# A change to a kernel

A Trainium2 kernel in Tile for eight cores. Each change is traced through the code before it is run; then its result is given, and at the end why.

## The inputs

From the reference program:

~~~python
kernel_name = 'mk_hybrid_d1_jaxref_r8_30f164'
~~~

The reference program's inputs, by name, type and shape, before any split over the cores:

~~~text
L0_attn_a_x: bfloat16 [8, 256, 128]
L0_attn_a_Qw: bfloat16 [128, 128]
L0_attn_a_Kw: bfloat16 [128, 128]
L0_attn_a_Vw: bfloat16 [128, 128]
L0_attn_b_W_DQ: bfloat16 [64, 8]
L0_attn_b_W_UQ: bfloat16 [8, 64]
L0_attn_b_W_DKV: bfloat16 [128, 8]
L0_attn_b_W_UKV: bfloat16 [16, 128]
L0_attn_b_W_QR: bfloat16 [64, 8]
L0_attn_b_W_KR: bfloat16 [64, 8]
L0_attn_b_W_O: bfloat16 [8, 8]
L0_attn_b_q_norm_w: bfloat16 [8]
L0_attn_b_k_norm_w: bfloat16 [8]
L0_ffn_ln1_g: bfloat16 [128]
L0_ffn_ln1_b: bfloat16 [128]
L0_ffn_ln2_g: bfloat16 [128]
L0_ffn_ln2_b: bfloat16 [128]
L0_ffn_wq: bfloat16 [128, 128]
L0_ffn_bq: bfloat16 [128]
L0_ffn_wk: bfloat16 [128, 128]
L0_ffn_bk: bfloat16 [128]
L0_ffn_wv: bfloat16 [128, 128]
L0_ffn_bv: bfloat16 [128]
L0_ffn_wo: bfloat16 [128, 128]
L0_ffn_bo: bfloat16 [128]
L0_ffn_gate_w: bfloat16 [128, 8]
L0_ffn_gate_b: bfloat16 [8]
L0_ffn_w1: bfloat16 [8, 128, 512]
L0_ffn_b1: bfloat16 [8, 512]
L0_ffn_w2: bfloat16 [8, 512, 128]
L0_ffn_b2: bfloat16 [8, 128]
~~~

## The kernel

This version passes the check below.

~~~python
from contextlib import nullcontext
import concourse.tile as tile
from concourse import bass, mybir
F32 = mybir.dt.float32
BF16 = mybir.dt.bfloat16
I32 = mybir.dt.int32
ALU = mybir.AluOpType
ACT = mybir.ActivationFunctionType
AX = mybir.AxisListType
EPS = 1e-5
WARM = 24
AHEAD = 3
POOL_MASKS = ((2, 3), (0, 1))
FIRST = ""
BUSY_START = 0
ACT_LN = (0, 0, 0, 0)
HELD = 2
BUSY_A = (0, 0)
BUSY_B = 2
BUSY_F = 14
DVE_EXPERTS = ((), ())
L_MIN, L_MAX = 1e-30, 1e30
def input_shard_spec():
    return {"L0_attn_a_x": (("core_a", "core_b", "hbm"), None, None)}
def kernel(tc, ins, outs):
    nc = tc.nc
    out = outs[0]
    I = {k.replace("L0_", ""): v for k, v in ins.items()}
    V, S, G, T = nc.vector, nc.scalar, nc.gpsimd, nc.tensor
    with (
        tc.tile_pool(name="const", bufs=1) as cp,
        tc.tile_pool(name="work", bufs=2) as wp,
        tc.tile_pool(name="psB", bufs=4, space=bass.MemoryType.PSUM) as pB,
        tc.tile_pool(name="psY", bufs=2, space=bass.MemoryType.PSUM) as pY,
        tc.tile_pool(name="pss", bufs=1, space=bass.MemoryType.PSUM) as pss,
    ):
        def ct(shape, name, dt=BF16):
            return cp.tile(shape, dt, name=name)
        def wt(shape, name, dt=F32, bufs=None):
            return wp.tile(shape, dt, name=name, tag=name, bufs=bufs)
        def ps_small(t, name, dt=F32):
            return pss.tile([128, 512 if dt == F32 else 1024], dt, name=name, tag="sm%d" % t)
        def ps_y(name):
            return pY.tile([128, 512], F32, name=name, tag="y")
        def ps_big(name):
            return pB.tile([128, 512], F32, name=name, tag="B")
        def row(ap):
            return ap.rearrange("(a f) -> a f", a=1)
        def col(ap):
            return ap.rearrange("(f a) -> f a", a=1)
        blk = tc.block(schedule_with_timeline_sim=True)
        blk.__enter__()
        ones = ct([128, 128], "ones")
        V.memset(ones[:], 1.0)
        ident = ct([128, 128], "ident")
        G.affine_select(out=ident[:], in_=ones[:], pattern=[[1, 128]], compare_op=ALU.is_equal, fill=0.0, base=0, channel_multiplier=-1)
        tri = ct([128, 128], "tri")
        G.affine_select(out=tri[:], in_=ones[:], pattern=[[1, 128]], compare_op=ALU.is_ge, fill=0.0, base=0, channel_multiplier=-1)
        mhalf = ct([128, 1], "mhalf", F32)
        V.memset(mhalf[:], -0.5)
        zer = ct([128, 128], "zer")
        V.memset(zer[:], 0.0)
        bpad = ct([128, 392], "bpad")
        V.memset(bpad[:], 0.0)
        b2row = ct([128, 1024], "b2row")
        sp, aq = nc.sync, nc.scalar
        xin = ct([128, 2, 128], "xin")
        sp.dma_start(out=xin[:], in_=I["attn_a_x"][0].rearrange("(j p) f -> p j f", p=128))
        qkvw = [ct([128, 128], "aw%d" % i) for i in range(3)]
        for i, n in enumerate(["Qw", "Kw", "Vw"]):
            (aq, sp, aq)[i].dma_start(out=qkvw[i][:], in_=I["attn_a_" + n][:, :])
        colb = ct([128, 4], "colb")
        def load_cols(ns):
            for i, n in ns:
                sp.dma_start(out=colb[:, i:i + 1], in_=col(I["ffn_" + n]))
        load_cols([(2, "ln2_g"), (3, "ln2_b"), (0, "ln1_g"), (1, "ln1_b")])
        fqkv = ct([128, 384], "fqkv")
        for i, n in enumerate(["wq", "wk", "wv"]):
            sp.dma_start(out=fqkv[:, i * 128:(i + 1) * 128], in_=I["ffn_" + n][:, :])
        for i, n in enumerate(["bq", "bk", "bv"]):
            sp.dma_start(out=bpad[0:1, i * 128:(i + 1) * 128], in_=row(I["ffn_" + n]))
        w1 = ct([128, 8, 512], "w1")
        for hh in range(2):
            sp.dma_start(out=w1[:, 4 * hh:4 * hh + 4, :], in_=I["ffn_w1"][4 * hh:4 * hh + 4].rearrange("e h f -> h e f"))
        bo_bc = ct([128, 128], "bo_bc")
        sp.dma_start(out=bo_bc[:], in_=row(I["ffn_bo"]).to_broadcast([128, 128]))
        b1_r = ct([1, 8, 512], "b1_r")
        sp.dma_start(out=b1_r[:], in_=I["ffn_b1"].rearrange("(a e) f -> a e f", a=1))
        small = {}
        for n, shape, src in [
            ("wdq", [64, 8], I["attn_b_W_DQ"][:, :]), ("wuq", [8, 64], I["attn_b_W_UQ"][:, :]),
            ("wdkv", [128, 8], I["attn_b_W_DKV"][:, :]), ("wuk", [8, 128], I["attn_b_W_UKV"][0:8, :]),
            ("wuv", [8, 128], I["attn_b_W_UKV"][8:16, :]), ("wqr", [64, 8], I["attn_b_W_QR"][:, :]),
            ("wkr", [64, 8], I["attn_b_W_KR"][:, :]), ("wob", [8, 8], I["attn_b_W_O"][:, :]),
        ]:
            small[n] = ct(shape, n)
            sp.dma_start(out=small[n][:], in_=src)
        nrm = ct([2, 8], "nrm")
        sp.dma_start(out=nrm[0:1, :], in_=row(I["attn_b_q_norm_w"]))
        sp.dma_start(out=nrm[1:2, :], in_=row(I["attn_b_k_norm_w"]))
        fwo = ct([128, 128], "fwo")
        sp.dma_start(out=fwo[:], in_=I["ffn_wo"][:, :])
        gw = ct([128, 8], "gw")
        sp.dma_start(out=gw[:], in_=I["ffn_gate_w"][:, :])
        sp.dma_start(out=bpad[0:1, 384:392], in_=row(I["ffn_gate_b"]))
        lsv = ct([128, 98], "lsv", F32)
        marks = {}
        def stats(x, t):
            st = wt([128, 6], "st%d" % t)
            mv = wt([128, 2], "mv%d" % t)
            V.bn_stats(out=st[:], in_=x)
            V.bn_aggr(out=mv[:], in_=st[:])
            return mv
        def rstd(mv, eps, t, act=False):
            if act:
                ln = wt([128, 1], "ln%d" % t)
                S.activation(out=ln[:], in_=mv[:, 1:2], func=ACT.Ln, bias=eps)
                r = wt([128, 1], "r%d" % t, bufs=4)
                S.activation(out=r[:], in_=ln[:], func=ACT.Exp, scale=-0.5)
                return r
            u = wt([128, 1], "u%d" % t, bufs=4)
            V.tensor_scalar(out=u[:], in0=mv[:, 1:2], scalar1=eps, scalar2=None, op0=ALU.add)
            r = wt([128, 1], "r%d" % t, bufs=4)
            G.tensor_tensor(out=r[:], in0=u[:], in1=mhalf[:], op=ALU.pow)
            return r
        def center_scale(dst, x, mv, r):
            marks["h"] = V.tensor_scalar(out=dst, in0=x, scalar1=mv[:, 0:1], scalar2=r[:], op0=ALU.subtract, op1=ALU.mult).ins
        def norm1(x, name, t, act):
            mv = stats(x, t)
            h = wt([128, 128], name + str(t), BF16)
            center_scale(h[:], x, mv, rstd(mv, EPS, t, act))
            return h
        def transpose_to(t, dst, h):
            p = ps_small(t, "pT", BF16)
            mark = T.transpose(p[:, 0:128], h, ident[:]).ins
            V.tensor_copy(dst, p[:, 0:128])
            return mark
        def safe_PT(t, pt_of, q, ks, scale, causal):
            n = 128 * len(ks)
            s = ps_big("ssafe")
            for i, kk in enumerate(ks):
                T.matmul(s[:, i * 128:(i + 1) * 128], q, kk, start=True, stop=True)
            sb = wt([128, 256], "ssb")
            V.tensor_copy(sb[:, 0:n], s[:, 0:n])
            if causal:
                V.tensor_add(sb[:, n - 128:n], sb[:, n - 128:n], trineg[:])
            m = wt([128, 1], "msafe")
            V.tensor_reduce(out=m[:], in_=sb[:, 0:n], axis=AX.X, op=ALU.max)
            nm = wt([128, 1], "nmsafe")
            V.tensor_scalar(out=nm[:], in0=m[:], scalar1=-scale, scalar2=None, op0=ALU.mult)
            P = wt([128, 256], "Psafe", BF16)
            S.activation(out=P[:, 0:n], in_=sb[:, 0:n], func=ACT.Exp, scale=scale, bias=nm[:])
            for i in range(len(ks)):
                transpose_to(t, pt_of(i), P[:, i * 128:(i + 1) * 128])
        def keep_busy(n, rhs):
            if n:
                p = ps_big("busy")
                for _ in range(n):
                    T.matmul(p[:, 0:128], zer[:], rhs, start=True, stop=True)
        def attn_a(x, safe):
            Va, QK, res = [], [], []
            sc = float(128 ** -0.5)
            for t in range(2):
                h = norm1(x[t], "ha", t, ACT_LN[0])
                hT = wt([128, 128], "hTa", BF16)
                transpose_to(t, hT[:], h[:])
                qp = ps_big("qp")
                for i in range(2):
                    T.matmul(qp[:, i * 128:(i + 1) * 128], qkvw[i][:], hT[:], start=True, stop=True)
                T.matmul(qp[:, 256:384], hT[:], qkvw[2][:], start=True, stop=True)
                keep_busy(0 if safe else BUSY_A[0], hT[:])
                qk = wt([128, 2, 128], "QKa", BF16)
                S.copy(qk[:], qp[:, 0:256].rearrange("p (i f) -> p i f", i=2))
                va = wt([128, 129], "Va", BF16)
                G.memset(va[:, 128:129], 1.0)
                V.tensor_copy(va[:, 0:128], qp[:, 256:384])
                Va.append(va)
                QK.append(qk)
                n = 128 * (t + 1)
                PT = wt([128, 256], "PTa", BF16)
                if safe:
                    safe_PT(t, lambda i: PT[:, i * 128:(i + 1) * 128], qk[:, 0, :], [QK[k][:, 1, :] for k in range(t + 1)], sc, True)
                else:
                    s = ps_small(t, "sa")
                    for k in range(t + 1):
                        T.matmul(s[:, k * 128:(k + 1) * 128], QK[k][:, 1, :], qk[:, 0, :], start=True, stop=True)
                    keep_busy(BUSY_A[1], qk[:, 1, :])
                    S.activation(out=PT[:, 0:n], in_=s[:, 0:n], func=ACT.Exp, scale=sc)
                    V.tensor_mul(PT[:, n - 128:n], PT[:, n - 128:n], tri[:])
                o = ps_y("oa")
                for k in range(t + 1):
                    T.matmul(o[:, 0:129], PT[:, k * 128:(k + 1) * 128], Va[k][:], start=(k == 0), stop=(k == t))
                x1 = wt([128, 128], "x1", bufs=4)
                l = lsv[:, t:t + 1]
                V.reciprocal(l, o[:, 128:129])
                V.scalar_tensor_tensor(out=x1[:], in0=o[:, 0:128], scalar=l, in1=x[t], op0=ALU.mult, op1=ALU.add)
                res.append(x1[:])
            return res
        class Heads:
            def __init__(self, st, causal, slot, safe, t, o=None):
                self.st, self.causal, self.slot, self.safe = st, causal, slot, safe
                self.banks = [list(range(i, 16, 4)) for i in range(4)]
                self.shift = 0.0 if causal else -40.0
                self.PT = wt([128, 2, 16, 128], "PT%d" % t, BF16)
                o = ps_y("o") if o is None else o
                T.matmul(o[:, 0:144], zer[:], mx4[:, 0:2, 0:72], start=True, stop=False, skip_group_check=True)
                self.o = o
                self.ov = o[:, 0:144].rearrange("p (h d) -> p h d", d=9)
                self.left = 0
            def blocks(self, todo, hold=None):
                PT = self.PT
                prev = None
                far = len(todo) > 4
                for slot, st, diag, b in todo:
                    s = ps_big("s")
                    if hold is not None and prev is not None and (self.causal or b >= 2):
                        with tc.issue_after(marks["bd"] if self.causal and b >= HELD else hold):
                            self.st["scores"](s, b, st)
                    else:
                        self.st["scores"](s, b, st)
                    d = PT[:, slot, 4 * b:4 * b + 4, :]
                    src = s[:].rearrange("p (j w) -> p j w", w=128)
                    with tc.issue_after(marks["rb"]) if hold is not None and self.causal and b >= HELD else nullcontext():
                        S.activation(out=d, in_=src, func=ACT.Exp, scale=float(8 ** -0.5), bias=self.shift)
                    if diag:
                        if b in POOL_MASKS[far]:
                            G.affine_select(out=d, in_=d, pattern=[[0, 4], [1, 128]], compare_op=ALU.is_ge, fill=0.0, base=0, channel_multiplier=-1)
                        else:
                            V.tensor_mul(d, d, tri[:].unsqueeze(1).to_broadcast([128, 4, 128]))
                    if prev is not None:
                        self.pv(*prev)
                        if self.causal and prev[0] == (1 if far else 0):
                            self.idle(BUSY_B)
                    prev = slot, (b,), st["V1"]
                self.pv(*prev)
            def idle(self, n):
                for _ in range(n):
                    T.matmul(self.o[:, 0:128], zer[:], mx4[:, 0, :], start=False, stop=False, skip_group_check=True)
            def safe_blocks(self, sts):
                for b, hs in enumerate(self.banks):
                    for i, h in enumerate(hs):
                        safe_PT(0, lambda k: self.PT[:, k, 4 * b + i, :], self.st["q"](h), [st["k"](h) for st in sts], float(8 ** -0.5), self.causal)
                for k, st in enumerate(sts):
                    self.pv(k, range(4), st["V1"])
            def pv(self, slot, bs, V1):
                for b in bs:
                    for i, h in enumerate(self.banks[b]):
                        T.matmul(self.ov[:, h, :], self.PT[:, slot, 4 * b + i, :], V1[:, h, :], start=False, stop=False, skip_group_check=True)
            def divided(self, dst):
                ov = self.ov
                l = lsv[:, self.slot:self.slot + 16]
                V.reciprocal(l, ov[:, :, 8])
                V.tensor_tensor(out=dst, in0=ov[:, :, 0:8], in1=l.unsqueeze(2).to_broadcast([128, 16, 8]), op=ALU.mult)
        def v1_of(p, t):
            v1 = wt([128, 16, 9], "v1%d" % t, BF16)
            G.memset(v1[:, :, 8:9], 1.0)
            V.tensor_copy(v1[:, :, 0:8], p.rearrange("p (h d) -> p h d", d=8))
            return v1
        hc = [[ct([128, 128], "hc%d%d" % (i, t)) for t in range(2)] for i in range(2)]
        for a in hc:
            for t_ in a:
                G.memset(t_[:, 0:1], 1.0)
        def masked_q(Q, t):
            Qm = wt([128, 4, 128], "Qm%d" % t, BF16)
            V.tensor_mul(Qm[:], Q[:].unsqueeze(1).to_broadcast([128, 4, 128]), mxg[:])
            return Qm
        def masked_k(K, t, Km=None):
            made = 0 if Km is None else 1
            Km = wt([128, 4, 128], "Km%d" % t, BF16) if Km is None else Km
            for js in (slice(0, 1), slice(1, 4))[made:]:
                n = js.stop - js.start
                V.tensor_mul(Km[:, js, :], K[:].unsqueeze(1).to_broadcast([128, n, 128]), mx4[:, js, :])
            return Km
        def masked_by_act(p, name, m, n=4):
            d = wt([128, 4, 128], name, BF16)
            for i in range(n):
                marks["K"] = S.activation(out=d[:, i, :], in_=p, func=ACT.Identity, scale=m[:, i:i + 1]).ins
            return d
        def masked(Qm, Km):
            def scores(s, b, keys):
                for g in range(4):
                    T.matmul(s[:, g * 128:(g + 1) * 128], keys["k"](b), Qm[:, g, :], start=True, stop=True)
            return (lambda h: Qm[:, h // 4, :]), (lambda h: Km[:, h % 4, :]), scores
        def fprep(x, t, C, on_act="", busy=0, act=False):
            st = {"x": x}
            mv = stats(x, t)
            r0 = rstd(mv, EPS * EPS / (1.0 + EPS), t, act)
            hn = hc[0][t]
            center_scale(hn[:, 1:128], x[:, 1:128], mv, r0)
            hT = wt([128, 128], "hT%d" % t, BF16)
            marks["pT"] = transpose_to(t, hT[:], hn[:])
            r1 = rstd(mv, EPS, t)
            z = wt([128, 128], "z%d" % t)
            G.tensor_scalar(out=z[:], in0=x, scalar1=mv[:, 0:1], scalar2=r1[:], op0=ALU.subtract, op1=ALU.mult)
            zb = wt([128, 128], "zb%d" % t)
            marks["z"] = G.tensor_tensor(out=zb[:], in0=z[:], in1=bo_bc[:], op=ALU.add).ins
            st["zb"] = zb
            qk = ps_small(t, "qk")
            W = C["Wqkv"]
            T.matmul(qk[:, 128:256], W[:, 128:256], hT[:], start=True, stop=True)
            T.matmul(qk[:, 0:128], W[:, 0:128], hT[:], start=True, stop=True)
            T.matmul(qk[:, 256:384], hT[:], W[:, 256:384], start=True, stop=True)
            keep_busy(busy, hT[:])
            def q_part():
                if "q" in on_act:
                    return masked_by_act(qk[:, 0:128], "Qm%d" % t, mgf)
                Q = wt([128, 128], "Q%d" % t, BF16)
                V.tensor_copy(Q[:], qk[:, 0:128])
                return masked_q(Q, t)
            def k_part():
                if "k" in on_act:
                    return masked_by_act(qk[:, 128:256], "Km%d" % t, m4f)
                Km = masked_by_act(qk[:, 128:256], "Km%d" % t, m4f, 1) if "1" in on_act else None
                K = wt([128, 128], "K%d" % t, BF16)
                marks["K"] = V.tensor_copy(K[:], qk[:, 128:256]).ins
                return masked_k(K, t, Km)
            if t:
                Km = k_part()
                Qm = q_part()
            else:
                Qm = q_part()
                Km = k_part()
            st["q"], st["k"], st["scores"] = masked(Qm, Km)
            st["V1"] = v1_of(qk[:, 256:384], t)
            return st
        def fheads(sts, slot, safe, C, setup=None, hold=None):
            ps = []
            for t in range(2):
                hd = Heads(sts[t], False, slot + 16 * t, safe, t)
                if safe:
                    hd.safe_blocks(sts)
                else:
                    for k in range(2):
                        hd.blocks([(k, sts[k], False, b) for b in range(4)], hold if not t and not k else None)
                ps.append(fpost(sts[t], hd, t, C))
                if t == 0 and setup is not None:
                    setup()
            return ps
        def fpost(st, hd, t, C):
            x = st["x"]
            on = wt([128, 16, 8], "on%d" % t, BF16)
            hd.divided(on[:])
            oT = wt([128, 128], "oT%d" % t, BF16)
            transpose_to(t, oT[:], on[:].rearrange("p h d -> p (h d)"))
            ap = ps_small(t, "ap")
            T.matmul(ap[:, 0:128], oT[:], fwo[:], start=True, stop=True)
            x2 = wt([128, 128], "x2%d" % t)
            V.tensor_add(x2[:], ap[:, 0:128], st["zb"][:])
            mv = stats(x2[:], t)
            h2 = hc[1][t]
            center_scale(h2[:, 1:128], x2[:, 1:128], mv, rstd(mv, EPS, t))
            acc = wt([128, 128], "acc0%d" % t)
            G.tensor_tensor(out=acc[:], in0=x, in1=x2[:], op=ALU.add)
            h2T = wt([128, 128], "h2T%d" % t, BF16)
            transpose_to(t, h2T[:], h2[:])
            lg = ps_small(t, "lg")
            T.matmul(lg[:, 0:8], h2T[:], C["gwh"][:], start=True, stop=False)
            T.matmul(lg[:, 0:8], h2T[:], C["gwl"][:], start=False, stop=True)
            mx = wt([128, 1], "mx%d" % t)
            V.tensor_reduce(out=mx[:], in_=lg[:, 0:8], axis=AX.X, op=ALU.max)
            eq = wt([128, 8], "eq%d" % t)
            V.scalar_tensor_tensor(out=eq[:], in0=lg[:, 0:8], scalar=mx[:], in1=wgt[:], op0=ALU.is_ge, op1=ALU.mult)
            mx2 = wt([128, 1], "mx2%d" % t)
            V.tensor_reduce(out=mx2[:], in_=eq[:], axis=AX.X, op=ALU.max)
            oh = wt([128, 8], "oh%d" % t)
            V.tensor_scalar(out=oh[:], in0=eq[:], scalar1=mx2[:], scalar2=None, op0=ALU.is_equal)
            return h2T, oh, acc, oT
        def moe(t, st, C, dst, warm=0, spare=True, last=False):
            h2T, oh, acc, oT = st
            w1s = C["w1s"]
            groups = ((0, 1, 2), (3, 4), (5, 6), (7,)) if last else ((0, 1, 2), (3, 4, 5), (6, 7))
            small_y = {5: t, 6: t, 7: 1 - t} if spare else {}
            mids, ys, sums = {}, {}, [acc]
            def first(ex):
                for exs in groups:
                    if ex == exs[0]:
                        y = ps_small(small_y[ex], "y6") if ex in small_y else ps_y("y")
                        n = 128 * len(exs)
                        T.matmul(y[:, 0:n], sel0[:], b2row[:, 128 * ex:128 * ex + n], start=True, stop=False, skip_group_check=True)
                        for i, e in enumerate(exs):
                            ys[e] = y[:, i * 128:(i + 1) * 128]
                mp = ps_big("mp")
                mid = mids[ex] = wt([128, 512], "mid", BF16, bufs=6)
                for c in range(4):
                    T.matmul(mp[:, c * 128:(c + 1) * 128], w1s[:, ex, c, :], h2T[:], start=True, stop=True)
                if ex in DVE_EXPERTS[t]:
                    V.tensor_scalar(out=mid[:], in0=mp[:], scalar1=0.0, scalar2=None, op0=ALU.max)
                else:
                    S.activation(out=mid[:], in_=mp[:], func=ACT.Relu)
            for ex in range(AHEAD):
                first(ex)
            for _ in range(warm):
                T.matmul(ys[0], zer[:], oT[:], start=False, stop=False, skip_group_check=True)
            for ex in range(8):
                if ex + AHEAD < 8:
                    first(ex + AHEAD)
                for c in range(4):
                    T.matmul(ys[ex], mids[ex][:, c * 128:(c + 1) * 128], w2[:, ex, c, :], start=False, stop=(c == 3), skip_group_check=True)
                for exs in groups:
                    if ex == exs[-1]:
                        for e in exs:
                            if e == 7:
                                m = wt([128, 128], "accm")
                                V.tensor_add(m[:], sums[0][:], sums[1][:])
                                V.scalar_tensor_tensor(out=dst, in0=ys[e], scalar=oh[:, e:e + 1], in1=m[:], op0=ALU.mult, op1=ALU.add)
                                continue
                            nacc = wt([128, 128], "acc", bufs=4)
                            if e == 1:
                                V.tensor_scalar(out=nacc[:], in0=ys[e], scalar1=oh[:, e:e + 1], scalar2=None, op0=ALU.mult)
                                sums.append(nacc)
                            else:
                                V.scalar_tensor_tensor(out=nacc[:], in0=ys[e], scalar=oh[:, e:e + 1], in1=sums[e % 2][:], op0=ALU.mult, op1=ALU.add)
                                sums[e % 2] = nacc
        def bnorm(x, t):
            h = norm1(x, "hb", t, ACT_LN[2] and t == 1)
            hT = wt([128, 128], "hTb%d" % t, BF16)
            transpose_to(t, hT[:], h[:])
            return hT
        def bprep(x, hT, t, B):
            qk = ps_small(t, "qkb")
            T.matmul(qk[:, 0:128], B["q"][:], hT[:], start=True, stop=True)
            marks["qkb"] = T.matmul(qk[:, 128:256], B["k"][:], hT[:], start=True, stop=True).ins
            o = ps_y("o")
            gv = o[:, 144:400]
            T.matmul(gv[:, 0:128], B["g"][:], hT[:], start=True, stop=True)
            T.matmul(gv[:, 128:256], hT[:], B["v"][:], start=True, stop=True)
            sq = wt([128, 256], "sq%d" % t, BF16)
            S.activation(out=sq[:], in_=qk[:, 0:256], func=ACT.Square)
            marks["bd"] = T.matmul(qk[:, 256:512], bd[:].rearrange("p h d -> p (h d)"), sq[:], start=True, stop=True).ins
            keep_busy((16, 0)[t], hT[:])
            rs = {}
            order = (("k", slice(384, 512)), ("q", slice(256, 384)))
            for n, c in order[::-1] if t else order:
                lr = wt([128, 128], "lr%d" % t + n)
                S.activation(out=lr[:], in_=qk[:, c], func=ACT.Ln, scale=0.125, bias=1.1920929e-07)
                rs[n] = wt([128, 128], "rb%d" % t + n)
                marks["rb"] = S.activation(out=rs[n][:], in_=lr[:], func=ACT.Exp, scale=-0.5).ins
            Kn = wt([128, 128], "Kn%d" % t)
            Q = wt([128, 128], "Qb%d" % t, BF16)
            def scaled(n, dst, c, w):
                V.scalar_tensor_tensor(out=dst[:], in0=qk[:, c], scalar=B["nw"][:, w:w + 1], in1=rs[n][:], op0=ALU.mult, op1=ALU.mult)
            both = (("k", Kn, slice(128, 256), 1), ("q", Q, slice(0, 128), 0))
            Ke = wt([128, 128], "Ke%d" % t, BF16)
            if t:
                scaled(*both[1])
                Qm = masked_q(Q, t)
                scaled(*both[0])
                V.tensor_add(Ke[:], gv[:, 0:128], Kn[:])
            else:
                scaled(*both[0])
                scaled(*both[1])
                V.tensor_add(Ke[:], gv[:, 0:128], Kn[:])
                Qm = masked_q(Q, t)
            q, k, scores = masked(Qm, masked_k(Ke, t))
            v1 = v1_of(gv[:, 128:256], t)
            return {"x": x, "o": o, "V1": v1, "q": q, "k": k, "scores": scores}
        def bheads(sts, t, slot, safe):
            hd = Heads(sts[t], True, slot + 16 * t, safe, t, sts[t]["o"])
            if safe:
                hd.safe_blocks(sts[:t + 1])
            else:
                todo = [(t, sts[t], True, b) for b in range(4)]
                if t:
                    far = [(0, sts[0], False, b) for b in range(4)]
                    todo = far[:2] + todo + far[2:]
                hd.blocks(todo, None if t else marks["qkb"])
            tmp = wt([128, 16, 8], "tmpb%d" % t)
            hd.divided(tmp[:])
            x1 = wt([128, 128], "x1%d" % t, bufs=4)
            V.tensor_add(x1[:], tmp[:].rearrange("p h d -> p (h d)"), sts[t]["x"])
            return x1[:]
        bd0 = ct([128, 16, 8], "bd0")
        bd = ct([128, 16, 8], "bd")
        msk4 = ct([128, 4], "msk4")
        mx4 = ct([128, 4, 128], "mx4")
        mg0 = ct([128, 4], "mg0")
        mskg = ct([128, 4], "mskg")
        m4f = ct([128, 4], "m4f", F32)
        mgf = ct([128, 4], "mgf", F32)
        mxg = ct([128, 4, 128], "mxg")
        wgt = ct([128, 8], "wgt", F32)
        sel0 = ct([128, 128], "sel0")
        w2 = ct([128, 8, 4, 128], "w2")
        def load_late():
            for h in range(2):
                G.memset(b2row[:, h * 512:(h + 1) * 512], 0.0)
            sp.dma_start(out=b2row[0:1, :], in_=I["ffn_b2"].rearrange("(a e) f -> a (e f)", a=1))
            for hh in range(2):
                sp.dma_start(out=w2[:, 4 * hh:4 * hh + 4], in_=I["ffn_w2"][4 * hh:4 * hh + 4].rearrange("e (c f) h -> f e c h", c=4))
        def setup_masks():
            G.affine_select(out=bd0[:], in_=ones[:].rearrange("p (h d) -> p h d", d=8), pattern=[[-8, 16], [0, 8]], compare_op=ALU.is_ge, fill=0.0, base=0, channel_multiplier=1)
            G.affine_select(out=bd[:], in_=bd0[:], pattern=[[8, 16], [0, 8]], compare_op=ALU.is_ge, fill=0.0, base=7, channel_multiplier=-1)
            with nc.allow_low_precision("sums of zeros and one one"):
                V.tensor_reduce(out=msk4[:], in_=bd[:, :, 0].rearrange("p (g j) -> p j g", j=4), axis=AX.X, op=ALU.add)
            G.affine_select(out=mg0[:], in_=ones[:, 0:4], pattern=[[-32, 4]], compare_op=ALU.is_ge, fill=0.0, base=0, channel_multiplier=1)
            G.affine_select(out=mskg[:], in_=mg0[:], pattern=[[32, 4]], compare_op=ALU.is_ge, fill=0.0, base=31, channel_multiplier=-1)
            V.tensor_copy(m4f[:], msk4[:])
            V.tensor_copy(mgf[:], mskg[:])
            S.copy(mxg[:], mskg[:].unsqueeze(2).to_broadcast([128, 4, 128]))
            S.copy(mx4[:], msk4[:].unsqueeze(2).to_broadcast([128, 4, 128]))
            G.iota(wgt[:], pattern=[[-1, 8]], base=8, channel_multiplier=0, allow_small_or_imprecise_dtypes=True)
            G.memset(sel0[:], 0.0)
            G.memset(sel0[0:1, :], 1.0)
        def fold(i, name, scale=1.0):
            cols = ct([128, 2], name + "c", F32)
            V.tensor_scalar(out=cols[:], in0=colb[:, i:i + 2], scalar1=scale, scalar2=None, op0=ALU.mult)
            A = ct([128, 128], name)
            V.tensor_scalar(out=A[:], in0=ident[:], scalar1=cols[:, 0:1], scalar2=None, op0=ALU.mult)
            V.tensor_scalar(out=A[0:1, :], in0=ones[0:1, :], scalar1=cols[0:1, 0:1], scalar2=-1.0, op0=ALU.mult, op1=ALU.mult)
            V.tensor_copy(A[:, 0:1], colb[:, i + 1:i + 2])
            return A
        def setup_ffn(C):
            A = fold(0, "A1", (1.0 + EPS) ** -0.5)
            p = ps_small(0, "fq")
            T.matmul(p[:, 0:384], A[:], fqkv[:], start=True, stop=True)
            W = ct([128, 384], "Wqkv")
            V.tensor_add(W[:], p[:, 0:384], bpad[:, 0:384])
            C["Wqkv"] = W
        def setup_gate(C):
            A = C["A2"]
            p = ps_small(1, "gwp")
            T.matmul(p[:, 0:8], A[:], gw[:], start=True, stop=True)
            g32 = ct([128, 8], "g32", F32)
            V.tensor_add(g32[:], p[:, 0:8], bpad[:, 384:392])
            C["gwh"] = ct([128, 8], "gwh")
            V.tensor_copy(C["gwh"][:], g32[:])
            C["gwl"] = ct([128, 8], "gwl")
            V.tensor_sub(C["gwl"][:], g32[:], C["gwh"][:])
        def setup_w1(C):
            A = C["A2"]
            w1s = C["w1s"] = ct([128, 8, 4, 128], "w1s")
            for ex in range(8):
                p = ps_big("w1p")
                T.matmul(p[:], A[:], w1[:, ex, :], start=True, stop=True)
                S.copy(w1s[:, ex], p[:].rearrange("p (c f) -> p c f", c=4))
        def add_b1(C):
            w1s = C["w1s"]
            for ex in range(0, 8, 2):
                V.tensor_tensor(out=w1s[0:1, ex:ex + 2], in0=w1s[0:1, ex:ex + 2], in1=b1_r[0:1, ex:ex + 2, :].rearrange("p e (c f) -> p e c f", c=4), op=ALU.add)
        def setup_b():
            def rep16(src, K, name):
                t = ct([K, 16, 8], name)
                V.tensor_copy(t[:], src.unsqueeze(1).to_broadcast([K, 16, 8]))
                return t[:].rearrange("p h d -> p (h d)")
            def blockdiag(lhsT, rhs, name):
                p = ps_small(1, "p_" + name)
                T.matmul(p[:, 0:128], lhsT, rhs, start=True, stop=True)
                t = ct([128, 128], name)
                V.tensor_mul(t[:], p[:, 0:128], bd[:].rearrange("p h d -> p (h d)"))
                return t
            s = small
            tps = ps_small(1, "tps", BF16)
            T.transpose(tps[0:64, 0:8], s["wuq"][:], ident[0:8, 0:8])
            T.transpose(tps[:, 16:24], s["wuk"][:], ident[0:8, 0:8])
            T.transpose(tps[0:8, 32:40], s["wob"][:], ident[0:8, 0:8])
            T.transpose(tps[0:8, 48:50], nrm[:], ident[0:2, 0:2])
            wuqT = rep16(tps[0:64, 0:8], 64, "wuqT")
            wukT = rep16(tps[:, 16:24], 128, "wukT")
            woT = ct([8, 8], "woT")
            V.tensor_copy(woT[:], tps[0:8, 32:40])
            nrmT = ct([8, 2], "nrmT")
            V.tensor_copy(nrmT[:], tps[0:8, 48:50])
            ups = ps_small(1, "ups")
            T.matmul(ups[:, 0:8], s["wuv"][:], woT[:], start=True, stop=True)
            seli = rep16(ident[0:8, 0:8], 8, "seli")
            T.matmul(ups[:, 16:18], seli, nrmT[:], start=True, stop=True)
            nw = ct([128, 2], "nw", F32)
            V.tensor_copy(nw[:], ups[:, 16:18])
            urep = rep16(ups[:, 0:8], 128, "urep")
            wdkvr = rep16(s["wdkv"][:], 128, "wdkvr")
            return {
                "q": blockdiag(rep16(s["wdq"][:], 64, "wdqr"), wuqT, "BDq"),
                "k": blockdiag(wdkvr, wukT, "BDk"),
                "v": blockdiag(wdkvr, urep, "BDv"),
                "g": blockdiag(rep16(s["wkr"][:], 64, "wkrr"), rep16(s["wqr"][:], 64, "wqrr"), "BDg"),
                "nw": nw,
            }
        mine = [ct([128, 128], "mine%d" % t) for t in range(2)]
        trineg = ct([128, 128], "trineg", F32)
        C, B = {}, {}
        xs = [xin[:, t, :] for t in range(2)]
        dsts = [m[:] for m in mine]
        def xo():
            return wt([128, 128], "xo", bufs=2)[:]
        def body(safe):
            keep_busy(0 if safe else BUSY_START, ones[:])
            x = attn_a(xs, safe)
            if not safe:
                setup_masks()
                with tc.issue_after(marks["h"]):
                    setup_ffn(C)
                    C["A2"] = fold(2, "A2")
                load_late()
            st = [fprep(x[0], 0, C, FIRST, 0, ACT_LN[1])]
            st.append(fprep(x[1], 1, C, "", 0, ACT_LN[1]))
            if not safe:
                with tc.issue_after(marks["z"]):
                    setup_w1(C)
                kmark = marks["K"]
            def setup_late():
                with tc.issue_after(kmark):
                    add_b1(C)
                    B.update(setup_b())
            if not safe:
                with tc.issue_after(kmark):
                    setup_gate(C)
            ps = fheads(st, 2, safe, C, None if safe else setup_late)
            y = [xo(), xo()]
            moe(0, ps[0], C, y[0], 0 if safe else WARM)
            hT = [bnorm(y[0], 0)]
            moe(1, ps[1], C, y[1], spare=False)
            hT.append(bnorm(y[1], 1))
            sb = [bprep(y[t], hT[t], t, B) for t in range(2)]
            x0 = bheads(sb, 0, 34, safe)
            x1 = bheads(sb, 1, 34, safe)
            st = [fprep(x1, 1, C, "", 0, ACT_LN[3])]
            marks["pT1"] = marks["pT"]
            st.insert(0, fprep(x0, 0, C, "qk", 0 if safe else BUSY_F))
            ps = fheads(st, 66, safe, C, None, marks["pT1"])
            moe(0, ps[0], C, dsts[0], 0 if safe else WARM)
            if not safe:
                flag()
            moe(1, ps[1], C, dsts[1], last=True)
        flag_i = ct([1, 1], "flag_i", I32)
        def flag():
            a = wt([128, 98], "fl_a")
            G.tensor_scalar(out=a[:], in0=lsv[:], scalar1=L_MIN, scalar2=None, op0=ALU.is_ge)
            b = wt([128, 98], "fl_b")
            G.tensor_scalar(out=b[:], in0=lsv[:], scalar1=L_MAX, scalar2=None, op0=ALU.is_le)
            G.tensor_tensor(out=b[:], in0=b[:], in1=a[:], op=ALU.mult)
            c = wt([128, 1], "fl_c", BF16)
            V.tensor_reduce(out=c[:], in_=b[:], axis=AX.X, op=ALU.min)
            p = ps_small(0, "fl_p")
            T.matmul(p[0:1, 0:1], c[:], ones[:, 0:1], start=True, stop=True)
            V.tensor_copy(flag_i[:], p[0:1, 0:1])
        S.preload_act_table_set("natural_log_exp_and_others")
        body(False)
        blk.__exit__(None, None, None)
        good = nc.values_load(flag_i[0:1, 0:1], min_val=0, max_val=128, engines=ENGS)
        with tc.If(good < 128, preferred_fallthrough_block=False):
            V.tensor_scalar(out=trineg[:], in0=ones[:], scalar1=0.0, scalar2=None, op0=ALU.mult)
            G.affine_select(out=trineg[:], in_=trineg[:], pattern=[[-1, 128]], compare_op=ALU.is_ge, fill=-1e38, base=0, channel_multiplier=1)
            body(True)
        every = ct([128, 8, 256], "every")
        parts = [every[64 * t:64 * t + 64] for t in range(2)]
        with tc.collective(replica_groups=[list(range(8))], shared_outs=[every[:]], sems=2) as cc:
            for t in range(2):
                cc.remote_dma_broadcast_einops(
                    parts[t].rearrange("q r (s f) -> q r s f", s=2), mine[t].rearrange_multi_partition("(q s) f -> q s f", s=2),
                    remote_sem=cc.sems[t], repeat="R q s f -> S q R s f",
                )
            for t in range(2):
                cc.wait_inc(cc.sems[t], 16, acquire=[parts[t]])
        view = out.rearrange("r (t q s) f -> t q r (s f)", t=2, s=2)
        for t, q in enumerate((nc.sync, nc.scalar)):
            q.dma_start(out=view[t], in_=parts[t])
E_ = mybir.EngineType
ENGS = [E_.PE, E_.Activation, E_.DVE, E_.Pool]
~~~

## The check

Each version is built for the chip and then run in the instruction-level simulator with its race detector on. The run must end, and the outputs must be finite and agree with the reference within bounds. A version can fail by a data race, a semaphore race, a deadlock, NaN or inf, wrong values, a read of memory that it has not written, or a refusal by the build. The simulator fills memory that was never written with NaN and refuses most reads of bytes that still belong to an earlier tile. Tile gives a tile its slot at its first write; tiles of one tag take their slots in the order in which the code first writes them, while other ready work may be reordered; a deadlock over slots is found when the kernel is built.

## Change 1, to the kernel above

~~~diff
--- before.py
+++ after.py
@@ -62,7 +62,8 @@
         V.memset(zer[:], 0.0)
         bpad = ct([128, 392], "bpad")
         V.memset(bpad[:], 0.0)
-        b2row = ct([128, 1024], "b2row")
+        b2 = ct([128, 128], "b2")
+        ohp = [ct([128, 128], "ohp%d" % t) for t in range(2)]
         sp, aq = nc.sync, nc.scalar
         xin = ct([128, 2, 128], "xin")
         sp.dma_start(out=xin[:], in_=I["attn_a_x"][0].rearrange("(j p) f -> p j f", p=128))
@@ -364,9 +365,10 @@
             V.tensor_reduce(out=mx2[:], in_=eq[:], axis=AX.X, op=ALU.max)
             oh = wt([128, 8], "oh%d" % t)
             V.tensor_scalar(out=oh[:], in0=eq[:], scalar1=mx2[:], scalar2=None, op0=ALU.is_equal)
-            return h2T, oh, acc, oT
+            G.tensor_scalar(out=ohp[t][:, 0:8], in0=eq[:], scalar1=mx2[:], scalar2=None, op0=ALU.is_equal)
+            return h2T, oh, acc, oT, lg
         def moe(t, st, C, dst, warm=0, spare=True, last=False):
-            h2T, oh, acc, oT = st
+            h2T, oh, acc, oT, lg = st
             w1s = C["w1s"]
             groups = ((0, 1, 2), (3, 4), (5, 6), (7,)) if last else ((0, 1, 2), (3, 4, 5), (6, 7))
             small_y = {5: t, 6: t, 7: 1 - t} if spare else {}
@@ -375,8 +377,6 @@
                 for exs in groups:
                     if ex == exs[0]:
                         y = ps_small(small_y[ex], "y6") if ex in small_y else ps_y("y")
-                        n = 128 * len(exs)
-                        T.matmul(y[:, 0:n], sel0[:], b2row[:, 128 * ex:128 * ex + n], start=True, stop=False, skip_group_check=True)
                         for i, e in enumerate(exs):
                             ys[e] = y[:, i * 128:(i + 1) * 128]
                 mp = ps_big("mp")
@@ -389,13 +389,17 @@
                     S.activation(out=mid[:], in_=mp[:], func=ACT.Relu)
             for ex in range(AHEAD):
                 first(ex)
-            for _ in range(warm):
-                T.matmul(ys[0], zer[:], oT[:], start=False, stop=False, skip_group_check=True)
+            keep_busy(warm, oT[:])
+            T.matmul(lg[:, 128:256], ohp[t][:], ident[:], start=True, stop=True)
+            ohT = wt([128, 128], "ohT%d" % t, BF16)
+            V.tensor_copy(ohT[:], lg[:, 128:256])
+            bias = lg[:, 256:384]
+            T.matmul(bias, ohT[:], b2[:], start=True, stop=True)
             for ex in range(8):
                 if ex + AHEAD < 8:
                     first(ex + AHEAD)
                 for c in range(4):
-                    T.matmul(ys[ex], mids[ex][:, c * 128:(c + 1) * 128], w2[:, ex, c, :], start=False, stop=(c == 3), skip_group_check=True)
+                    T.matmul(ys[ex], mids[ex][:, c * 128:(c + 1) * 128], w2[:, ex, c, :], start=(c == 0), stop=(c == 3))
                 for exs in groups:
                     if ex == exs[-1]:
                         for e in exs:
@@ -406,7 +410,7 @@
                                 continue
                             nacc = wt([128, 128], "acc", bufs=4)
                             if e == 1:
-                                V.tensor_scalar(out=nacc[:], in0=ys[e], scalar1=oh[:, e:e + 1], scalar2=None, op0=ALU.mult)
+                                V.scalar_tensor_tensor(out=nacc[:], in0=ys[e], scalar=oh[:, e:e + 1], in1=bias, op0=ALU.mult, op1=ALU.add)
                                 sums.append(nacc)
                             else:
                                 V.scalar_tensor_tensor(out=nacc[:], in0=ys[e], scalar=oh[:, e:e + 1], in1=sums[e % 2][:], op0=ALU.mult, op1=ALU.add)
@@ -479,12 +483,12 @@
         mgf = ct([128, 4], "mgf", F32)
         mxg = ct([128, 4, 128], "mxg")
         wgt = ct([128, 8], "wgt", F32)
-        sel0 = ct([128, 128], "sel0")
         w2 = ct([128, 8, 4, 128], "w2")
         def load_late():
-            for h in range(2):
-                G.memset(b2row[:, h * 512:(h + 1) * 512], 0.0)
-            sp.dma_start(out=b2row[0:1, :], in_=I["ffn_b2"].rearrange("(a e) f -> a (e f)", a=1))
+            G.memset(b2[:], 0.0)
+            for a in ohp:
+                G.memset(a[:], 0.0)
+            sp.dma_start(out=b2[0:8, :], in_=I["ffn_b2"][:, :])
             for hh in range(2):
                 sp.dma_start(out=w2[:, 4 * hh:4 * hh + 4], in_=I["ffn_w2"][4 * hh:4 * hh + 4].rearrange("e (c f) h -> f e c h", c=4))
         def setup_masks():
@@ -499,8 +503,6 @@
             S.copy(mxg[:], mskg[:].unsqueeze(2).to_broadcast([128, 4, 128]))
             S.copy(mx4[:], msk4[:].unsqueeze(2).to_broadcast([128, 4, 128]))
             G.iota(wgt[:], pattern=[[-1, 8]], base=8, channel_multiplier=0, allow_small_or_imprecise_dtypes=True)
-            G.memset(sel0[:], 0.0)
-            G.memset(sel0[0:1, :], 1.0)
         def fold(i, name, scale=1.0):
             cols = ct([128, 2], name + "c", F32)
             V.tensor_scalar(out=cols[:], in0=colb[:, i:i + 2], scalar1=scale, scalar2=None, op0=ALU.mult)
@@ -617,7 +619,7 @@
             marks["pT1"] = marks["pT"]
             st.insert(0, fprep(x0, 0, C, "qk", 0 if safe else BUSY_F))
             ps = fheads(st, 66, safe, C, None, marks["pT1"])
-            moe(0, ps[0], C, dsts[0], 0 if safe else WARM)
+            moe(0, ps[0], C, dsts[0])
             if not safe:
                 flag()
             moe(1, ps[1], C, dsts[1], last=True)
~~~

### Trace

1. The hunks, in order.
 - Constants: `b2row` goes; `b2` [128,128] and two `ohp` [128,128] come, all bf16 with bufs=1.
 - `fpost`: a Pool `tensor_scalar` writes `ohp[t][:, 0:8]`; `lg` (tag `sm%d`, one bank, bufs=1) is returned.
 - `moe` head: unpacks `lg`.
 - `first`: the `sel0`/`b2row` matmul goes.
 - After `first(0..2)`: the warm loop becomes `keep_busy` (tag `B`). `lg[:, 128:256]` and `lg[:, 256:384]` are written, with a new `ohT` between them.
 - Main loop: `start=(c == 0)`, and no `skip_group_check`.
 - e == 1: an STT with `in1=bias`.
 - `load_late`: memsets `b2` and `ohp`, loads `b2[0:8]`.
 - `setup_masks`: `sel0` goes. Last `moe(0)`: no warm.

2. Who writes `b2` and `ohp` before their reads? `load_late` runs once, in `body(False)`, ahead of `fheads`. It zeroes all of both, then the DMA fills `b2[0:8, :]`. `fpost` fills 8 columns of `ohp[t]`. The safe pass reuses these constants, with columns 8..127 still zero. All bytes are written. The Pool operands `eq`, `mx2` and `ohp` are all SBUF, so the ban on GpSimd in PSUM is not touched.

3. Is the algebra right? `ohp.T @ ident` gives [expert, token], rows 8..127 zero. `ohT.T @ b2` gives, per token, the b2 row of the chosen expert. Each of the eight y terms is scaled by its one-hot, and the bias enters once, at e == 1. The intended sum is therefore the old one, and exact 0/1 values survive bf16.

4. Does `start=(c == 0)` spoil a neighbour sharing the bank? For group (0,1,2), ex 0 runs c = 0..3 into columns 0:128, and ex 1's `start` then clears the bits of the whole bank. Ex 0 is complete by then and the clear leaves data alone. Matmuls run in program order on TensorE, so no two groups are open at once. The same holds for `lg`: the gate logits in 0:8 ended with `stop=True` before the two later writes. That place is clean.

5. Are the operands of the new STT legal? `in0=ys[e]` with e = 1 is `y[:, 128:256]` of a `ps_y` tile, in PSUM. `in1=bias` is `lg[:, 256:384]`, also PSUM. The Trainium skill's PSUM page says a VectorE instruction may take at most one tensor input from PSUM, and that a second is read as zeros with no error. Elsewhere this kernel pairs PSUM with SBUF: `ap` with `zb`, `gv` with `Kn`. On the chip the b2 term would therefore be lost. Whether the builder rejects such a pair is not shown. This is a fault, met no earlier than run time on the printed evidence.

6. Lifetime of `lg` in the fast path. Formerly its last reader was `eq` in `fpost`. Now its release waits for the e == 1 read in `moe`. Tag `sm0` between `fpost(0)` and `moe(0)` in `body(False)`: `setup_late` uses `ps_small(1, ...)` in `setup_b`; `Heads` for t = 1 uses `ps_big` and `ps_y`; `fpost(1)` uses `sm1`. Nothing takes `sm0`. Inside `moe(0)`, y6 (ex 6) takes `sm0`, and its first write is now the c == 0 matmul at ex 6, after the bias read at ex 2. `moe(1)` follows `bnorm(y[0], 0)`, which is on `sm0`, while `lg` of t = 1 sits in `sm1`. No cycle here.

7. The last `moe(1, ..., last=True)`: `first(5)` is called at the top of ex 2, before the bias read at the bottom of ex 2, and names `sm1`, which `lg` holds. Does this block? A tile takes its slot at first write, and with the `sel0` matmul gone that write is at ex 5. The read at ex 2 precedes it. Expert 7 goes to `sm0`, after `fl_p`. This suspicion closes on the removed matmul.

8. `keep_busy(warm, oT[:])` takes one of the four `B` slots, after mp 0..2. Those three are drained by ScalarE into `mid` (bufs=6), and the busy tile has only its own matmuls as accessors, so it is freed. `zer` and `oT` are written before.

9. The safe path, `body(True)`, is traced and scheduled whatever `good` turns out to be. In `fheads`, t = 0 runs `hd.safe_blocks(sts)` and then `fpost`, leaving `lg` in `sm0`. Then t = 1 runs `hd.safe_blocks(sts)`, whose call is `safe_PT(0, lambda k: ...)`, with a constant 0. That ends in `transpose_to(t, ...)`, so `ps_small(0, "pT", BF16)`: tag `sm0`, one slot. The first `pT` of t = 1 must wait for the release of `lg` of t = 0.

10. Can `lg` be released by running `moe(0)` early? Its last access reads `ys[1]`, which needs `mids[1]`, which needs `mp = ps_big("mp")`, tag `B`. Tiles of one tag are first written in code order, and 16 `ssafe` tiles of t = 1 stand before any `mp` in `B`. With `pT` blocked: `Psafe` 1 and 2 fill both slots waiting for their transposes; `ssb` 3 and 4 fill both of theirs; `ssafe` 5 to 8 fill the four `B` slots. The ninth `ssafe` cannot be written, so neither can any `mp`.

11. The ring: `pT` waits for `lg`; `lg` waits for the e == 1 read; that waits for `mp`; `mp` waits for `ssafe` 9 to 16; those wait for `Psafe` slots and hence for `pT`. Before the change `lg` ended at `eq` inside `fpost(0)`, whose inputs all precede `safe_PT` of t = 1, so the ring was absent.

12. Ranking. The slot cycle in the safe body is certain on every order of ready work and is found when the kernel is built. The two-PSUM-input STT would cost the bias only if a run were reached; a builder check on it is the one thing that could come earlier, and no line shows one. The forecast is that the build stops on a deadlock over the `sm0` slot.

Verdict before the run: it deadlocks (chance of passing: 4 in 100).

### Result

The version was refused by the build.

~~~text
AssertionError: scalar_tensor_tensor: in0 and in1 cannot both be in PSUM; an instruction reads at most one non-scalar input from PSUM (copy one to SBUF first)
~~~

## Trying a fix

Step 5 found it: `in0=ys[e]` and `in1=bias` of the e == 1 `scalar_tensor_tensor` are the message's two PSUM inputs. The repair supplies `bias` in SBUF; a `B` tile for the transpose and product also keeps `lg` out of `moe`, which removes the ring of steps 9 to 11.

~~~diff
--- before.py
+++ after.py
@@ -367,7 +367,7 @@
             V.tensor_scalar(out=oh[:], in0=eq[:], scalar1=mx2[:], scalar2=None, op0=ALU.is_equal)
             G.tensor_scalar(out=ohp[t][:, 0:8], in0=eq[:], scalar1=mx2[:], scalar2=None, op0=ALU.is_equal)
-            return h2T, oh, acc, oT, lg
+            return h2T, oh, acc, oT
         def moe(t, st, C, dst, warm=0, spare=True, last=False):
-            h2T, oh, acc, oT, lg = st
+            h2T, oh, acc, oT = st
             w1s = C["w1s"]
             groups = ((0, 1, 2), (3, 4), (5, 6), (7,)) if last else ((0, 1, 2), (3, 4, 5), (6, 7))
@@ -391,9 +391,11 @@
                 first(ex)
             keep_busy(warm, oT[:])
-            T.matmul(lg[:, 128:256], ohp[t][:], ident[:], start=True, stop=True)
+            bp = ps_big("bp")
+            T.matmul(bp[:, 0:128], ohp[t][:], ident[:], start=True, stop=True)
             ohT = wt([128, 128], "ohT%d" % t, BF16)
-            V.tensor_copy(ohT[:], lg[:, 128:256])
-            bias = lg[:, 256:384]
-            T.matmul(bias, ohT[:], b2[:], start=True, stop=True)
+            V.tensor_copy(ohT[:], bp[:, 0:128])
+            T.matmul(bp[:, 128:256], ohT[:], b2[:], start=True, stop=True)
+            bias = wt([128, 128], "bias")
+            V.tensor_copy(bias[:], bp[:, 128:256])
             for ex in range(8):
                 if ex + AHEAD < 8:
@@ -411,5 +413,5 @@
                             nacc = wt([128, 128], "acc", bufs=4)
                             if e == 1:
-                                V.scalar_tensor_tensor(out=nacc[:], in0=ys[e], scalar=oh[:, e:e + 1], in1=bias, op0=ALU.mult, op1=ALU.add)
+                                V.scalar_tensor_tensor(out=nacc[:], in0=ys[e], scalar=oh[:, e:e + 1], in1=bias[:], op0=ALU.mult, op1=ALU.add)
                                 sums.append(nacc)
                             else:
~~~

The e == 1 instruction now has one PSUM input, and `lg` ends in `fpost` as before the change, so the safe pass can reuse `sm0`. The new `bp` needs only `ohp`, `ident`, `ohT` and `b2`, and its two copies release it before `first(3)` needs more than four `B` slots. `bias` adds 1 KiB per partition. The remaining risk is TensorE order among groups that share one `y` bank, which queue order should keep. Chance of passing: 85 in 100.

The patched version passed the check.

The pass confirms that the two-input call is now accepted and that no slot deadlock remains; the patched version was not run on a chip. The patch cures the fault and keeps the change, giving up the reuse of the `lg` bank. The forecast's "before `first(3)` needs more than four `B` slots" is false where `keep_busy` runs: `bp` is then already the fifth `B` tile, after three `mp` and `busy`. Moving it off `lg` was not tested alone.

## Why change 1 failed

A VectorE instruction may take at most one tensor input from PSUM, by the Trainium skill's PSUM page, and the build refuses this `scalar_tensor_tensor` for breaking that rule. Where an operand lies is fixed by its tile's pool; the per-partition scalar does not count. Before the change expert 1 used `V.tensor_scalar` with the one tensor `ys[e]`, and the other experts add `sums[e % 2][:]` or `m[:]`, which are SBUF tiles from `wt`.

On a chip. The build refuses this version, so no program exists and nothing reaches a chip.

The trace in hindsight. Step 5 found the right line and rule, then set it down as "met no earlier than run time on the printed evidence", and step 12 wrongly said that it "would cost the bias only if a run were reached" and put the slot cycle first. Where both operands lie is fixed by their pools, so a build can object to the call itself. The order was also printed: `body(False)` issues this call before `blk.__exit__(None, None, None)`, while the cycle of steps 9 to 11 needs `body(True)`, which comes later.

No run shows that cycle. Its counts hold on recount: two `Psafe`, two `ssb` and four `B` slots stop the ninth of 16 `ssafe` tiles, so it is likely real in the failing version.

The patched version does not have it. There the last access of `lg` is again `eq` in `fpost`, so `sm0` is released without any `mp`.

To carry over. When a change adds a tensor input to a VectorE instruction, or moves one to another pool, trace each tensor input to its pool and allow only one in PSUM. A breach fixed by the pools can be refused at the call, so rank it ahead of slot deadlocks in code that is issued later.
